# A change to a kernel

A Trainium2 kernel in raw Bass. Each change is traced through the code before it is run; then its result is given, and at the end why.

## The inputs

From the reference program:

~~~python
kernel_name = 'mk_audio_tower_d1_tok_audfeat1024_r4_1b0c00'
~~~

The reference program's inputs, by name, type and shape:

~~~text
x: float32 [16, 375, 256]
L0_tok_W: float32 [256, 768]
L0_tok_b: float32 [256]
L0_attn_Wi: float32 [768, 256]
L0_attn_conv_w: float32 [384, 1, 4]
L0_attn_conv_b: float32 [384]
L0_attn_Wg: float32 [768, 384]
L0_attn_bg: float32 [768]
L0_attn_forget_base: float32 [384]
L0_attn_Wo: float32 [256, 384]
L0_ffn_w1: float32 [1024, 256]
L0_ffn_b1: float32 [1024]
L0_ffn_w2: float32 [256, 1024]
L0_ffn_b2: float32 [256]
~~~

## The kernel

This version passes the check below. Parts that the changes do not touch are left out, as marked.

~~~python
from contextlib import ExitStack
import concourse.bass as bass
from concourse import mybir
ALU = mybir.AluOpType
ACT = mybir.ActivationFunctionType
F32 = mybir.dt.float32
F32R = mybir.dt.float32r
P = 128
NSEQ = 16
T_IN = 375
DIM = 256
SHIFTS = (0, 3, 6)
T = T_IN - SHIFTS[-1]
TP = T + 1
TT = 123
NT = T // TT
KX = DIM // P
HID = 384
KH = HID // P
FF = 1024
KF = FF // P
PART = ((0, 5), (5, 8))
TAPS = 4
NJ = len(SHIFTS) * KX
LN_EPS = 1e-5
BETA_EPS = 1e-6
GATE_C = -8.0
S_CONVW, S_CONVB, S_BG, S_BASE, S_B1 = 0, 12, 15, 21, 24
S_COLS = 32
BANK_FG = (7, 0, 1, 5, 6, 4)
BANK_T2 = (2, 3)
BANK_TOK = (7, 0, 1)
BANK_E = (5, 6, 4, 2, 3, 1, 5, 6)
BANK_T1 = (7, 0)
BANK_U = (7, 0, 1)
BANK_GATE = (2, 3, 4)
BANK_ATT = (5, 6, 4)
BANK_FFN = 2
def need(eng, sem, value):
    if isinstance(value, int) and value <= 0:
        return
    eng.wait_ge(sem, value)
def at(i, k):
    return isinstance(i, int) and i == k
def tower(nc, xT, wtokT, wiT, wgT, woT, w1T, w2T, params, rows, out):
    with ExitStack() as ctx:
        def sb(name, shape, dt=F32):
            return ctx.enter_context(nc.sbuf_tensor(name, shape, dt))
        def sem(name):
            return ctx.enter_context(nc.semaphore(name))
        ps = ctx.enter_context(nc.psum_tensor("ps", [P, 8, 512], F32))
        tok_wh, tok_wl = sb("tok_wh", [P, NJ, DIM], F32R), sb("tok_wl", [P, NJ, DIM], F32R)
        wi_h, wi_l = sb("wi_h", [P, KX, 2 * HID], F32R), sb("wi_l", [P, KX, 2 * HID], F32R)
        wg_h, wg_l = sb("wg_h", [P, KH, 2 * HID], F32R), sb("wg_l", [P, KH, 2 * HID], F32R)
        wo_h, wo_l = sb("wo_h", [P, KH, DIM], F32R), sb("wo_l", [P, KH, DIM], F32R)
        w1_sign = sb("w1_sign", [P, KX, FF], F32R)
        w2_sign = sb("w2_sign", [P, KF, DIM], F32R)
        stage_a, stage_b = sb("stage_a", [P, 2048]), sb("stage_b", [P, 2048])
# ... lines 59 to 63 left out
        decay_c = sb("decay_c", [P, KH])
        sp = sb("sp", [P, 6, KH])
        ident = sb("ident", [P, P])
        ones = sb("ones", [P, P])
        mhalf = sb("mhalf", [P, NT])
        ln_bias = sb("ln_bias", [P, 1])
        x_raw = sb("x_raw", [P, 2, KX, T_IN])
        x_h, x_l = sb("x_h", [P, KX, T_IN], F32R), sb("x_l", [P, KX, T_IN], F32R)
        h = sb("h", [P, 2, NT, DIM])
        outb = sb("outb", [P, 2, NT, DIM])
        ffn_s = sb("ffn_s", [P, NT, DIM])
        xn1, xn2 = sb("xn1", [P, NT, DIM]), sb("xn2", [P, NT, DIM])
# ... lines 76 to 80 left out
        xa_h, xa_l = sb("xa_h", [P, KX, TP], F32R), sb("xa_l", [P, KX, TP], F32R)
# ... lines 82 to 90 left out
        stage_c = g[:, :, :].rearrange("p a b -> p (a b)")[:, 0:KH * 2 * HID]
        g_h, g_l = sb("g_h", [P, KF, T], F32R), sb("g_l", [P, KF, T], F32R)
        in_x = [sem("in_x0"), sem("in_x1")]
        in_tok, in_wi, in_wg, in_wo = sem("in_tok"), sem("in_wi"), sem("in_wg"), sem("in_wo")
        in_w1, in_w2, in_par, in_row = sem("in_w1"), sem("in_w2"), sem("in_par"), sem("in_row")
        out_stored = [sem("out_stored0"), sem("out_stored1")]
        consts_ready, ident_zero, ident_ready, pads_ready = (
            sem("consts_ready"), sem("ident_zero"), sem("ident_ready"), sem("pads_ready"))
        w_hi, w_lo = sem("w_hi"), sem("w_lo")
        sp_step, sp_exp = sem("sp_step"), sem("sp_exp")
        sign_part, signs_ready = sem("sign_part"), sem("signs_ready")
        abs_ready, alpha_sum, alpha_ready = sem("abs_ready"), sem("alpha_sum"), sem("alpha_ready")
        x_hi, x_split = sem("x_hi"), sem("x_split")
        tok_done, h_ready = sem("tok_done"), sem("h_ready")
# ... lines 105 to 107 left out
        xn1_ready, t1_done, xa_hi, xa_lo = sem("xn1_ready"), sem("t1_done"), sem("xa_hi"), sem("xa_lo")
        gi_done = sem("gi_done")
        tap0_ready, taps, u_hi, u_lo = sem("tap0_ready"), sem("taps"), sem("u_hi"), sem("u_lo")
        gate_ready = sem("gate_ready")
        fg_done, tanh_ready = sem("fg_done"), sem("tanh_ready")
# ... lines 113 to 117 left out
        xn2_ready, t2_done, xb_hi, xb_lo = sem("xn2_ready"), sem("t2_done"), sem("xb_hi"), sem("xb_lo")
        ff1_done, g_ready, g_hi, g_lo = sem("ff1_done"), sem("g_ready"), sem("g_hi"), sem("g_lo")
        ffn_done, ffn_scaled, outb_ready, out_ready = (
            sem("ffn_done"), sem("ffn_scaled"), sem("outb_ready"), sem("out_ready"))
        def raw(a):
            return a.bitcast(F32)
        def steps(eng, body):
            for i in (0, 1):
                body(i, i % 2)
            with eng.Fori(1, NSEQ // 2 - 1) as pair:
                body(2 * pair, 0)
                body(2 * pair + 1, 1)
            for i in (NSEQ - 2, NSEQ - 1):
                body(i, i % 2)
        def exists(i):
            return not isinstance(i, int) or 0 <= i < NSEQ
        block = ctx.enter_context(nc.Block())
        @block.sync
        def _(sp_eng):
            def load(n, p):
                need(sp_eng, x_split, n - 1)
                sp_eng.dma_start(x_raw[:, p], xT[n]).then_inc(in_x[p], 16)
            def store(n, p):
                need(sp_eng, out_ready, n + 1)
                sp_eng.dma_start(out[n], outb[0:TT, p]).then_inc(out_stored[p], 16)
            load(0, 0)
            sp_eng.dma_start(stage_a[:, 0:NJ * DIM], wtokT).then_inc(in_tok, 16)
            load(1, 1)
            sp_eng.dma_start(stage_c[:, :], wgT).then_inc(in_wg, 16)
            sp_eng.wait_ge(w_hi, 1)
            sp_eng.wait_ge(w_lo, 1)
            sp_eng.dma_start(stage_a[:, :], w1T).then_inc(in_w1, 16)
            def body(i, p):
                if exists(i + 2):
                    load(i + 2, p)
                if exists(i - 1):
                    store(i - 1, 1 - p)
# ... lines 155 to 159 left out
        def _(pool):
# ... lines 161 to 170 left out
            def split_x(n, p):
                pool.wait_ge(x_hi, n + 1)
                pool.tensor_tensor(x_l[:, :, :], x_raw[:, p], raw(x_h[:, :, :]), ALU.subtract).then_inc(x_split, 1)
            def rsqrt(n, which):
                pool.wait_ge(veps_ready[which], n + 1)
                pool.tensor_tensor(rstd[which][0:TT, :], var_eps[which][0:TT, :], mhalf[0:TT, :],
                                   ALU.pow).then_inc(rstd_ready[which], 1)
            def body(i, p):
                if exists(i + 1):
                    rsqrt(i + 1, 0)
                if exists(i + 2):
                    split_x(i + 2, p)
# ... lines 183 to 188 left out
                if exists(i - 1):
                    finish(i - 1, 1 - p)
            def finish(n, p):
                pool.wait_ge(outb_ready, n + 1)
                pool.wait_ge(ffn_scaled, n + 1)
                pool.tensor_tensor(outb[0:TT, p], outb[0:TT, p], ffn_s[0:TT], ALU.add).then_inc(out_ready, 1)
            split_x(0, 0)
            rsqrt(0, 0)
            split_x(1, 1)
            pool.wait_ge(in_row, 16)
            steps(pool, body)
            finish(NSEQ - 1, (NSEQ - 1) % 2)
        @block.scalar
        def _(act):
            act.dma_start(par[:, :], params).then_inc(in_par, 16)
            act.dma_start(row[:, :, :], rows.partition_broadcast(P)).then_inc(in_row, 16)
            act.dma_start(stage_b[:, 0:KX * 2 * HID], wiT).then_inc(in_wi, 16)
            act.wait_ge(sp_step, 2)
            act.activation(sp[:, 2], sp[:, 1], ACT.Exp, scale=-1.0).then_inc(sp_exp, 1)
            def hi_part(dst, src, arrived):
                act.wait_ge(arrived, 16)
                act.activation(dst, src, ACT.Copy).then_inc(w_hi, 1)
            def x_part(n, p):
                act.wait_ge(in_x[p], 8 * (n - p) + 16)
                need(act, tok_done, 3 * n)
                act.activation(x_h[:, :, :], x_raw[:, p], ACT.Copy).then_inc(x_hi, 1)
            x_part(0, 0)
            hi_part(tok_wh[:, :, :].rearrange("p a b -> p (a b)"), stage_a[:, 0:NJ * DIM], in_tok)
            hi_part(wi_h[:, :, :].rearrange("p a b -> p (a b)"), stage_b[:, 0:KX * 2 * HID], in_wi)
            hi_part(wg_h[:, :, :].rearrange("p a b -> p (a b)"), stage_c[:, :], in_wg)
            def xa_parts(n):
                for c in range(KX):
                    act.wait_ge(t1_done, 2 * n + c + 1)
                    if c == 0:
                        need(act, gi_done, 6 * n)
                    act.activation(xa_h[:, c, 0:T], ps[:, BANK_T1[c], 0:T], ACT.Copy).then_inc(xa_hi, 1)
            def last_tap(n):
                for c in range(KH):
                    act.wait_ge(gi_done, 6 * n + c + 1)
                    if c == 0:
                        need(act, v_ready, n)
                        need(act, u_lo, 3 * n)
                    act.activation(uc[:, c], ps[:, BANK_U[c], 0:T], ACT.Identity,
                                   scale=par[:, S_CONVW + TAPS * c + 3:S_CONVW + TAPS * c + 4],
                                   bias=par[:, S_CONVB + c:S_CONVB + c + 1]).then_inc(tap0_ready, 1)
# ... lines 234 to 239 left out
            def u_parts(n):
                need(act, fg_done, 6 * n)
                for c in range(KH):
                    act.wait_ge(taps, 9 * n + 6 + c + 1)
                    act.activation(u_h[:, c, 0:T], uc[:, c], ACT.Copy).then_inc(u_hi, 1)
# ... lines 245 to 254 left out
            def xb_parts(n):
                for c in range(KX):
                    act.wait_ge(t2_done, 2 * n + c + 1)
                    if c == 0:
                        need(act, ff1_done, 8 * n)
                    act.activation(xb_h[:, c, 0:T], ps[:, BANK_T2[c], 0:T], ACT.Copy).then_inc(xb_hi, 1)
# ... lines 261 to 272 left out
                act.wait_ge(ln_ready, n + 1)
                act.activation(beta[:, :, :], beta[:, :, :], ACT.Exp, scale=0.5).then_inc(beta_ready, 1)
            def ffn_gelu(n, half):
                for c in range(*PART[half]):
                    act.wait_ge(ff1_done, 8 * n + c + 1)
                    if c == PART[half][0]:
                        need(act, g_lo, 2 * n - 1 + half)
                    act.activation(g[:, c], ps[:, BANK_E[c], 0:T], ACT.Gelu, scale=alpha1[:, c:c + 1],
                                   bias=par[:, S_B1 + c:S_B1 + c + 1]).then_inc(g_ready, 1)
            def ffn_hi(n, half):
                a, b = PART[half]
                act.wait_ge(g_ready, 8 * n + b)
                need(act, ffn_done, n)
                act.activation(g_h[:, a:b], g[:, a:b],
                               ACT.Copy).then_inc(g_hi, 1)
            def y_part(n):
                act.wait_ge(y_ready, n + 1)
                need(act, att_done, 3 * n)
                act.activation(y_h[:, :, :], state[:, :, :], ACT.Copy).then_inc(y_hi, 1)
            act.wait_ge(in_par, 16)
            x_part(1, 1)
            xa_parts(0)
            last_tap(0)
            gate_gelu(0, 0)
            u_parts(0)
            act.wait_ge(w_hi, 3)
            act.wait_ge(w_lo, 3)
            act.dma_start(stage_c[:, 0:KH * DIM], woT).then_inc(in_wo, 16)
            act.dma_start(stage_b[:, :], w2T).then_inc(in_w2, 16)
            act.wait_ge(sp_step, 12)
            def body(i, p):
                gates_tanh(i)
                if exists(i - 1):
                    xb_parts(i - 1)
                decays(i)
                if at(i, 1):
                    act.wait_ge(w_lo, 4)
                if at(i, 0):
                    hi_part(wo_h[:, :, :].rearrange("p a b -> p (a b)"), stage_c[:, 0:KH * DIM], in_wo)
                if exists(i - 1):
                    ffn_gelu(i - 1, 0)
                if exists(i + 1):
                    xa_parts(i + 1)
                if exists(i - 1):
                    ffn_hi(i - 1, 0)
                if exists(i - 1):
# ... lines 319 to 327 left out
                    x_part(i + 2, p)
                if exists(i + 1):
                    u_parts(i + 1)
                if at(i, 0):
                    for k, stage in enumerate((stage_a, stage_b)):
                        act.wait_ge(signs_ready, k + 1)
                        act.activation(stage[:, :], stage[:, :], ACT.Abs).then_inc(abs_ready, 1)
                    act.wait_ge(alpha_ready, 2)
            steps(act, body)
            n = NSEQ - 1
            xb_parts(n)
            for half in (0, 1):
                ffn_gelu(n, half)
                ffn_hi(n, half)
        @block.vector
        def _(dve):
            step = [0]
            def sp_op(ins):
                step[0] += 1
                ins.then_inc(sp_step, 1)
                dve.wait_ge(sp_step, step[0])
            dve.wait_ge(in_par, 16)
            base = par[:, S_BASE:S_BASE + KH]
            sp_op(dve.tensor_scalar(sp[:, 0], base, -1.0, None, ALU.mult))
            sp_op(dve.tensor_tensor(sp[:, 1], base, sp[:, 0], ALU.max))
            sp_op(dve.tensor_scalar(half_bg[:, :], par[:, S_BG:S_BG + 2 * KH], 0.5, None, ALU.mult))
            dve.wait_ge(sp_exp, 1)
            sp_op(dve.tensor_scalar(sp[:, 3], sp[:, 2], 2.0, None, ALU.add))
            sp_op(dve.reciprocal(sp[:, 4], sp[:, 3]))
            sp_op(dve.tensor_tensor(sp[:, 2], sp[:, 2], sp[:, 4], ALU.mult))
            sp_op(dve.tensor_tensor(sp[:, 3], sp[:, 2], sp[:, 2], ALU.mult))
            last = 9
            for k in range(last, 0, -1):
                src = sp[:, 4] if k < last else sp[:, 5]
                if k == last:
                    ins = dve.memset(sp[:, 5], 0.0)
                    ins.then_inc(sp_step, 1)
                    step[0] += 1
                    dve.wait_ge(sp_step, step[0])
                sp_op(dve.scalar_tensor_tensor(out=sp[:, 4], in0=src, scalar=1.0 / (2 * k + 1), in1=sp[:, 3],
                                               op0=ALU.add, op1=ALU.mult))
            sp_op(dve.scalar_tensor_tensor(out=sp[:, 4], in0=sp[:, 4], scalar=1.0, in1=sp[:, 2],
                                           op0=ALU.add, op1=ALU.mult))
            sp_op(dve.tensor_scalar(sp[:, 0], base, 0.0, 0.5 * GATE_C, ALU.max, ALU.mult))
            sp_op(dve.scalar_tensor_tensor(out=decay_c[:, :], in0=sp[:, 4], scalar=GATE_C, in1=sp[:, 0],
                                           op0=ALU.mult, op1=ALU.add))
            assert step[0] >= 12
            def lo_part(k, dst, src, hi):
                dve.wait_ge(w_hi, k)
                dve.tensor_tensor(dst, src, raw(hi), ALU.subtract).then_inc(w_lo, 1)
            def flat(a):
                return a[:, :, :].rearrange("p a b -> p (a b)")
            lo_part(1, flat(tok_wl), stage_a[:, 0:NJ * DIM], flat(tok_wh))
            lo_part(2, flat(wi_l), stage_b[:, 0:KX * 2 * HID], flat(wi_h))
            def signs(k, dst, stage, arrived):
                dve.wait_ge(arrived, 16)
                dve.tensor_scalar(dst, stage, 0.0, None, ALU.is_lt).then_inc(sign_part, 1)
                dve.wait_ge(sign_part, k)
                dve.scalar_tensor_tensor(out=dst, in0=stage, scalar=0.0, in1=raw(dst), op0=ALU.is_gt,
                                         op1=ALU.subtract).then_inc(signs_ready, 1)
# ... lines 388 to 412 left out
            def norm(n, p, which, xn, ready, transposed):
                dve.wait_ge(rstd_ready[which], n + 1)
                need(dve, transposed, 2 * n)
                for t in range(NT):
                    dve.tensor_scalar(xn[0:TT, t], h[0:TT, p, t], mean[which][0:TT, t:t + 1],
                                      rstd[which][0:TT, t:t + 1], ALU.subtract, ALU.mult).then_inc(ready, 1)
            def xa_low(n):
                for c in range(KX):
                    dve.wait_ge(xa_hi, 2 * n + c + 1)
                    dve.tensor_tensor(xa_l[:, c, 0:T], ps[:, BANK_T1[c], 0:T], raw(xa_h[:, c, 0:T]),
                                      ALU.subtract).then_inc(xa_lo, 1)
            def conv(n, delays):
                for d in delays:
# ... lines 426 to 434 left out
            def u_low(n):
                for c in range(KH):
                    dve.wait_ge(u_hi, 3 * n + c + 1)
                    dve.tensor_tensor(u_l[:, c, 0:T], uc[:, c], raw(u_h[:, c, 0:T]), ALU.subtract).then_inc(u_lo, 1)
# ... lines 439 to 442 left out
            def xb_low(n):
                for c in range(KX):
                    dve.wait_ge(xb_hi, 2 * n + c + 1)
                    dve.tensor_tensor(xb_l[:, c, 0:T], ps[:, BANK_T2[c], 0:T], raw(xb_h[:, c, 0:T]),
                                      ALU.subtract).then_inc(xb_lo, 1)
            def scale_input(n):
                dve.wait_ge(v_ready, n + 1)
                dve.wait_ge(beta_ready, n + 1)
                dve.tensor_tensor(state[:, :, :], state[:, :, :], beta[:, :, :], ALU.mult).then_inc(xt_ready, 1)
            def recur(n):
                dve.wait_ge(xt_ready, n + 1)
                for c in range(KH):
                    dve.tensor_tensor_scan(state[:, c], decay[:, c], state[:, c], 0.0, ALU.mult,
                                           ALU.add).then_inc(scanned, 1)
            def gated(n, p):
                dve.wait_ge(scanned, 3 * n + 3)
                dve.wait_ge(gate_ready, 3 * n + 3)
                dve.tensor_tensor(state[:, :, :], state[:, :, :], gate[:, p], ALU.mult).then_inc(y_ready, 1)
            def y_low(n):
                dve.wait_ge(y_hi, n + 1)
                dve.tensor_tensor(y_l[:, :, :], state[:, :, :], raw(y_h[:, :, :]), ALU.subtract).then_inc(y_lo, 1)
            def ffn_low(n, half):
                a, b = PART[half]
                dve.wait_ge(g_hi, 2 * n + half + 1)
                dve.tensor_tensor(g_l[:, a:b], g[:, a:b], raw(g_h[:, a:b]), ALU.subtract).then_inc(g_lo, 1)
            def add_att(n, p):
                for t in range(NT):
                    dve.wait_ge(att_done, 3 * n + t + 1)
                    dve.tensor_tensor(h[0:TT, p, t], h[0:TT, p, t], ps[0:TT, BANK_ATT[t], 0:DIM],
                                      ALU.add).then_inc(h2_ready, 1)
                for t in range(NT):
                    dve.wait_ge(h2_ready, 3 * n + t + 1)
                    dve.bn_stats(stats[1][0:TT, t], h[0:TT, p, t]).then_inc(bn_ready[1], 1)
                moments(n, 1)
            def scale_ffn(n):
                dve.wait_ge(ffn_done, n + 1)
                need(dve, out_ready, n)
                prod = ps[0:TT, BANK_FFN:BANK_FFN + 2].rearrange("p b n -> p (b n)")
                for t in range(NT):
                    ins = dve.tensor_tensor(ffn_s[0:TT, t], prod[:, t * DIM:(t + 1) * DIM], alpha2[0:TT, :],
                                            ALU.mult)
                ins.then_inc(ffn_scaled, 1)
            dve.wait_ge(in_row, 16)
            add_tok(0, 0)
            norm(0, 0, 0, xn1, xn1_ready, t1_done)
            xa_low(0)
            lo_part(3, flat(wg_l), stage_c[:, :], flat(wg_h))
            conv(0, (1, 2, 3))
            u_low(0)
            def body(i, p):
                if at(i, 0):
                    signs(1, flat(w1_sign), stage_a[:, :], in_w1)
                input_term(i)
                if exists(i - 1):
                    xb_low(i - 1)
                if exists(i + 1):
                    add_tok(i + 1, 1 - p)
                scale_input(i)
                if exists(i + 1):
                    norm(i + 1, 1 - p, 0, xn1, xn1_ready, t1_done)
                recur(i)
                if exists(i + 1):
                    xa_low(i + 1)
                gated(i, p)
                if exists(i - 1):
                    ffn_low(i - 1, 0)
                if at(i, 0):
                    lo_part(4, flat(wo_l), stage_c[:, 0:KH * DIM], flat(wo_h))
                y_low(i)
                if exists(i + 1):
                    conv(i + 1, (1,))
                if exists(i - 1):
                    ffn_low(i - 1, 1)
                if exists(i + 1):
                    conv(i + 1, (2, 3))
                    u_low(i + 1)
                if at(i, 0):
                    signs(2, flat(w2_sign), stage_b[:, :], in_w2)
                add_att(i, p)
                norm(i, p, 1, xn2, xn2_ready, t2_done)
                if exists(i - 1):
                    scale_ffn(i - 1)
                if at(i, 0):
                    dve.wait_ge(alpha_sum, 1)
                    dve.tensor_scalar(alpha1[:, :], ps[:, 2, 0:2 * KF:2], 1.0 / DIM, None,
                                      ALU.mult).then_inc(alpha_ready, 1)
                    dve.wait_ge(alpha_sum, 2)
                    dve.tensor_scalar(alpha2[:, :], ps[:, 3, 0:DIM], 1.0 / FF, None, ALU.mult).then_inc(alpha_ready, 1)
            steps(dve, body)
            n = NSEQ - 1
            xb_low(n)
            ffn_low(n, 0)
            ffn_low(n, 1)
            scale_ffn(n)
        @block.tensor
        def _(pe):
            def split_product(acc, pairs, first=True, last=True):
                for k, (a, b) in enumerate(pairs):
                    ins = pe.matmul(acc, a, b, start=(first and k == 0), stop=(last and k == len(pairs) - 1))
                return ins
            def A(n):
                pe.wait_ge(x_split, n + 1)
                for t in range(NT):
                    need(pe, tanh_ready, 6 * (n - 1) + t + 1)
                    pairs = []
                    for j in range(NJ):
                        f0 = t * TT + SHIFTS[j // KX]
# ... lines 550 to 552 left out
            def transposes(n, xn, ready, banks, done):
                for t in range(NT):
                    pe.wait_ge(ready, 3 * n + t + 1)
                    for c in range(KX):
                        ins = pe.transpose(ps[:, banks[c], t * TT:(t + 1) * TT], xn[0:TT, t, c * P:(c + 1) * P],
                                           ident[0:TT, 0:TT])
                        if t == NT - 1:
                            ins.then_inc(done, 1)
            def B(n, prev):
                for m in range(2 * KH):
                    held = {2: 5, 3: 3, 4: 4, 5: 2}
                    if exists(prev) and m in held:
                        pe.wait_ge(g_ready, 8 * prev + held[m] + 1)
                    if at(n, 1) and m in (2, 5):
                        pe.wait_ge(tanh_ready, m + 1)
                    bank = BANK_U[m] if m < KH else BANK_GATE[m - KH]
                    f0 = HID + m * P if m < KH else (m - KH) * P
                    for k in range(KX):
                        wh, wl = wi_h[:, k, f0:f0 + P], wi_l[:, k, f0:f0 + P]
                        if m == 0:
                            pe.wait_ge(xa_lo, 2 * n + k + 1)
                        ins = split_product(ps[:, bank, 0:TP], [(wh, xa_h[:, k]), (wl, xa_h[:, k]), (wh, xa_l[:, k])],
                                            k == 0, k == KX - 1)
                    ins.then_inc(gi_done, 1)
            def C(n):
                for m in range(2 * KH):
                    if m >= KH:
                        need(pe, h2_ready, 3 * (n - 1) + (m - KH) + 1)
                    for k in range(KH):
                        wh, wl = wg_h[:, k, m * P:(m + 1) * P], wg_l[:, k, m * P:(m + 1) * P]
                        if m == 0:
                            pe.wait_ge(u_lo, 3 * n + k + 1)
# ... lines 585 to 587 left out
            def D(n, prev):
                pe.wait_ge(y_lo, n + 1)
                for t in range(NT):
# ... lines 591 to 595 left out
                    for k in range(KH):
                        yh, yl = (y[:, k, t * TT:(t + 1) * TT] for y in (y_h, y_l))
                        pairs += [(yh, wo_h[:, k]), (yh, wo_l[:, k]), (yl, wo_h[:, k])]
                    split_product(ps[0:TT, BANK_ATT[t], 0:DIM], pairs).then_inc(att_done, 1)
            def E(n, half):
                for c in range(*PART[half]):
                    if c == 0:
                        pe.wait_ge(xb_lo, 2 * n + 2)
                    if c < 3 and exists(n + 1):
                        pe.wait_ge(tanh_ready, 6 * (n + 1) + 4 + c)
                    if c >= 6:
                        pe.wait_ge(g_ready, 8 * n + c - 5)
                    pairs = []
                    for k in range(KX):
                        w = w1_sign[:, k, c * P:(c + 1) * P]
                        pairs += [(w, xb_h[:, k]), (w, xb_l[:, k])]
                    split_product(ps[:, BANK_E[c], 0:TP], pairs).then_inc(ff1_done, 1)
            def F(n):
                pe.wait_ge(g_lo, 2 * n + 2)
                if exists(n + 2):
                    pe.wait_ge(gate_ready, 3 * (n + 2) + 2)
                prod = ps[0:TT, BANK_FFN:BANK_FFN + 2].rearrange("p b n -> p (b n)")
                for t in range(NT):
                    pairs = []
                    for c in range(KF):
                        pairs += [(gp[:, c, t * TT:(t + 1) * TT], w2_sign[:, c]) for gp in (g_h, g_l)]
                    ins = split_product(prod[:, t * DIM:(t + 1) * DIM], pairs)
                ins.then_inc(ffn_done, 1)
            pe.wait_ge(w_lo, 1)
            A(0)
            pe.wait_ge(ident_ready, 1)
            transposes(0, xn1, xn1_ready, BANK_T1, t1_done)
            pe.wait_ge(w_lo, 2)
            pe.wait_ge(pads_ready, 6)
            B(0, -1)
            pe.wait_ge(w_lo, 3)
            def body(i, p):
                C(i)
                if exists(i - 1):
                    need(pe, ffn_scaled, i - 1)
                    if at(i, 1):
                        pe.wait_ge(alpha_ready, 2)
                    transposes(i - 1, xn2, xn2_ready, BANK_T2, t2_done)
                if exists(i + 1):
                    A(i + 1)
                if exists(i - 1):
                    E(i - 1, 0)
                if exists(i + 1):
                    transposes(i + 1, xn1, xn1_ready, BANK_T1, t1_done)
                if exists(i - 1):
                    E(i - 1, 1)
                if exists(i + 1):
                    B(i + 1, i - 1)
                if at(i, 0):
                    pe.wait_ge(w_lo, 4)
                D(i, i - 1)
                if exists(i - 1):
                    F(i - 1)
                if at(i, 0):
                    pe.wait_ge(gate_ready, 5)
                    pe.wait_ge(consts_ready, 3)
                    for c in range(KF):
                        if c == 0:
                            pe.wait_ge(abs_ready, 1)
                        for k in range(KX):
                            ins = pe.matmul(ps[:, 2, 2 * c:2 * c + 2],
# ... lines 662 to 665 left out
                    for c in range(KF):
                        ins = pe.matmul(ps[:, 3, 0:DIM], ones[:, :], stage_b[:, c * DIM:(c + 1) * DIM],
                                        start=(c == 0), stop=(c == KF - 1))
                    ins.then_inc(alpha_sum, 1)
            steps(pe, body)
            n = NSEQ - 1
            need(pe, ffn_scaled, n)
            transposes(n, xn2, xn2_ready, BANK_T2, t2_done)
            E(n, 0)
            E(n, 1)
            F(n)
def chunked(a, k):
    import numpy as np
    return np.ascontiguousarray(a.reshape(k, P, a.shape[1]).transpose(1, 0, 2).reshape(P, k * a.shape[1]))
def kernel(x, L0_tok_W, L0_tok_b, L0_attn_Wi, L0_attn_conv_w, L0_attn_conv_b, L0_attn_Wg, L0_attn_bg,
# ... lines 681 to 700 left out
    args = [nc.dram_tensor(name, a.shape, F32, kind="ExternalInput").ap() for name, a in arrays.items()]
    out = nc.dram_tensor("out", (NSEQ, T, DIM), F32, kind="ExternalOutput").ap()
# ... lines 703 to 706 left out
~~~

## The check

Each version is built for the chip and then run in the instruction-level simulator with its race detector on. The run must end, and the outputs must be finite and agree with the reference within bounds. A version can fail by a data race, a semaphore race, a deadlock, NaN or inf, wrong values, a read of memory that it has not written, or a refusal by the build. The simulator fills memory that was never written with NaN and refuses most reads of bytes that still belong to an earlier tile.

## Change 1, to the kernel above

~~~diff
--- before.py
+++ after.py
@@ -20,6 +20,7 @@
 FF = 1024
 KF = FF // P
 PART = ((0, 5), (5, 8))
+LAST_PART = ((0, 3), (3, 6), (6, 8))
 TAPS = 4
 NJ = len(SHIFTS) * KX
 LN_EPS = 1e-5
@@ -27,11 +28,13 @@
 GATE_C = -8.0
 S_CONVW, S_CONVB, S_BG, S_BASE, S_B1 = 0, 12, 15, 21, 24
 S_COLS = 32
+SP_STEPS = 20
 BANK_FG = (7, 0, 1, 5, 6, 4)
 BANK_T2 = (2, 3)
 BANK_TOK = (7, 0, 1)
 BANK_E = (5, 6, 4, 2, 3, 1, 5, 6)
 BANK_T1 = (7, 0)
+BANK_T1_FIRST = (5, 6)
 BANK_U = (7, 0, 1)
 BANK_GATE = (2, 3, 4)
 BANK_ATT = (5, 6, 4)
@@ -40,6 +43,8 @@
     if isinstance(value, int) and value <= 0:
         return
     eng.wait_ge(sem, value)
+def parts(n):
+    return LAST_PART if at(n, NSEQ - 1) else PART
 def at(i, k):
     return isinstance(i, int) and i == k
 def tower(nc, xT, wtokT, wiT, wgT, woT, w1T, w2T, params, rows, out):
@@ -67,6 +72,7 @@
         ones = sb("ones", [P, P])
         mhalf = sb("mhalf", [P, NT])
         ln_bias = sb("ln_bias", [P, 1])
+        tok_raw = stage_a[:, 0:NJ * DIM].rearrange("p (j o) -> p j o", j=NJ)
         x_raw = sb("x_raw", [P, 2, KX, T_IN])
         x_h, x_l = sb("x_h", [P, KX, T_IN], F32R), sb("x_l", [P, KX, T_IN], F32R)
         h = sb("h", [P, 2, NT, DIM])
@@ -91,7 +97,8 @@
         stage_c = g[:, :, :].rearrange("p a b -> p (a b)")[:, 0:KH * 2 * HID]
         g_h, g_l = sb("g_h", [P, KF, T], F32R), sb("g_l", [P, KF, T], F32R)
         in_x = [sem("in_x0"), sem("in_x1")]
-        in_tok, in_wi, in_wg, in_wo = sem("in_tok"), sem("in_wi"), sem("in_wg"), sem("in_wo")
+        in_tok = [sem("in_tok0"), sem("in_tok1")]
+        in_wi, in_wg, in_wo = sem("in_wi"), sem("in_wg"), sem("in_wo")
         in_w1, in_w2, in_par, in_row = sem("in_w1"), sem("in_w2"), sem("in_par"), sem("in_row")
         out_stored = [sem("out_stored0"), sem("out_stored1")]
         consts_ready, ident_zero, ident_ready, pads_ready = (
@@ -141,11 +148,14 @@
                 need(sp_eng, out_ready, n + 1)
                 sp_eng.dma_start(out[n], outb[0:TT, p]).then_inc(out_stored[p], 16)
             load(0, 0)
-            sp_eng.dma_start(stage_a[:, 0:NJ * DIM], wtokT).then_inc(in_tok, 16)
+            for k in (0, 1):
+                cols = slice(k * NJ // 2 * DIM, (k + 1) * NJ // 2 * DIM)
+                sp_eng.dma_start(stage_a[:, cols], wtokT[:, cols]).then_inc(in_tok[k], 16)
+            sp_eng.dma_start(stage_b[:, 0:KX * 2 * HID], wiT).then_inc(in_wi, 16)
             load(1, 1)
             sp_eng.dma_start(stage_c[:, :], wgT).then_inc(in_wg, 16)
-            sp_eng.wait_ge(w_hi, 1)
-            sp_eng.wait_ge(w_lo, 1)
+            sp_eng.wait_ge(w_hi, 2)
+            sp_eng.wait_ge(w_lo, 2)
             sp_eng.dma_start(stage_a[:, :], w1T).then_inc(in_w1, 16)
             def body(i, p):
                 if exists(i + 2):
@@ -176,7 +186,7 @@
                 pool.tensor_tensor(rstd[which][0:TT, :], var_eps[which][0:TT, :], mhalf[0:TT, :],
                                    ALU.pow).then_inc(rstd_ready[which], 1)
             def body(i, p):
-                if exists(i + 1):
+                if exists(i + 1) and not at(i, 0):
                     rsqrt(i + 1, 0)
                 if exists(i + 2):
                     split_x(i + 2, p)
@@ -193,16 +203,15 @@
                 pool.wait_ge(ffn_scaled, n + 1)
                 pool.tensor_tensor(outb[0:TT, p], outb[0:TT, p], ffn_s[0:TT], ALU.add).then_inc(out_ready, 1)
             split_x(0, 0)
+            split_x(1, 1)
             rsqrt(0, 0)
-            split_x(1, 1)
+            rsqrt(1, 0)
             pool.wait_ge(in_row, 16)
             steps(pool, body)
-            finish(NSEQ - 1, (NSEQ - 1) % 2)
         @block.scalar
         def _(act):
             act.dma_start(par[:, :], params).then_inc(in_par, 16)
             act.dma_start(row[:, :, :], rows.partition_broadcast(P)).then_inc(in_row, 16)
-            act.dma_start(stage_b[:, 0:KX * 2 * HID], wiT).then_inc(in_wi, 16)
             act.wait_ge(sp_step, 2)
             act.activation(sp[:, 2], sp[:, 1], ACT.Exp, scale=-1.0).then_inc(sp_exp, 1)
             def hi_part(dst, src, arrived):
@@ -213,15 +222,17 @@
                 need(act, tok_done, 3 * n)
                 act.activation(x_h[:, :, :], x_raw[:, p], ACT.Copy).then_inc(x_hi, 1)
             x_part(0, 0)
-            hi_part(tok_wh[:, :, :].rearrange("p a b -> p (a b)"), stage_a[:, 0:NJ * DIM], in_tok)
+            for k in (0, 1):
+                js = slice(k * NJ // 2, (k + 1) * NJ // 2)
+                hi_part(tok_wh[:, js], tok_raw[:, js], in_tok[k])
             hi_part(wi_h[:, :, :].rearrange("p a b -> p (a b)"), stage_b[:, 0:KX * 2 * HID], in_wi)
             hi_part(wg_h[:, :, :].rearrange("p a b -> p (a b)"), stage_c[:, :], in_wg)
-            def xa_parts(n):
+            def xa_parts(n, banks):
                 for c in range(KX):
                     act.wait_ge(t1_done, 2 * n + c + 1)
                     if c == 0:
                         need(act, gi_done, 6 * n)
-                    act.activation(xa_h[:, c, 0:T], ps[:, BANK_T1[c], 0:T], ACT.Copy).then_inc(xa_hi, 1)
+                    act.activation(xa_h[:, c, 0:T], ps[:, banks[c], 0:T], ACT.Copy).then_inc(xa_hi, 1)
             def last_tap(n):
                 for c in range(KH):
                     act.wait_ge(gi_done, 6 * n + c + 1)
@@ -273,14 +284,14 @@
                 act.wait_ge(ln_ready, n + 1)
                 act.activation(beta[:, :, :], beta[:, :, :], ACT.Exp, scale=0.5).then_inc(beta_ready, 1)
             def ffn_gelu(n, half):
-                for c in range(*PART[half]):
+                for c in range(*parts(n)[half]):
                     act.wait_ge(ff1_done, 8 * n + c + 1)
-                    if c == PART[half][0]:
-                        need(act, g_lo, 2 * n - 1 + half)
+                    if c == parts(n)[half][0]:
+                        need(act, g_lo, 2 * n if at(n, NSEQ - 1) else 2 * n - 1 + half)
                     act.activation(g[:, c], ps[:, BANK_E[c], 0:T], ACT.Gelu, scale=alpha1[:, c:c + 1],
                                    bias=par[:, S_B1 + c:S_B1 + c + 1]).then_inc(g_ready, 1)
             def ffn_hi(n, half):
-                a, b = PART[half]
+                a, b = parts(n)[half]
                 act.wait_ge(g_ready, 8 * n + b)
                 need(act, ffn_done, n)
                 act.activation(g_h[:, a:b], g[:, a:b],
@@ -291,28 +302,33 @@
                 act.activation(y_h[:, :, :], state[:, :, :], ACT.Copy).then_inc(y_hi, 1)
             act.wait_ge(in_par, 16)
             x_part(1, 1)
-            xa_parts(0)
+            xa_parts(0, BANK_T1)
+            act.wait_ge(w_hi, 4)
+            act.wait_ge(w_lo, 4)
+            act.dma_start(stage_c[:, 0:KH * DIM], woT).then_inc(in_wo, 16)
+            act.dma_start(stage_b[:, :], w2T).then_inc(in_w2, 16)
             last_tap(0)
             gate_gelu(0, 0)
+            xa_parts(1, BANK_T1_FIRST)
             u_parts(0)
-            act.wait_ge(w_hi, 3)
-            act.wait_ge(w_lo, 3)
-            act.dma_start(stage_c[:, 0:KH * DIM], woT).then_inc(in_wo, 16)
-            act.dma_start(stage_b[:, :], w2T).then_inc(in_w2, 16)
-            act.wait_ge(sp_step, 12)
+            act.wait_ge(sp_step, SP_STEPS)
+            for k, stage in enumerate((stage_a, stage_b)):
+                act.wait_ge(signs_ready, k + 1)
+                act.activation(stage[:, :], stage[:, :], ACT.Abs).then_inc(abs_ready, 1)
             def body(i, p):
                 gates_tanh(i)
                 if exists(i - 1):
                     xb_parts(i - 1)
                 decays(i)
                 if at(i, 1):
-                    act.wait_ge(w_lo, 4)
+                    act.wait_ge(w_lo, 5)
+                    act.wait_ge(alpha_ready, 2)
                 if at(i, 0):
                     hi_part(wo_h[:, :, :].rearrange("p a b -> p (a b)"), stage_c[:, 0:KH * DIM], in_wo)
                 if exists(i - 1):
                     ffn_gelu(i - 1, 0)
-                if exists(i + 1):
-                    xa_parts(i + 1)
+                if exists(i + 1) and not at(i, 0):
+                    xa_parts(i + 1, BANK_T1)
                 if exists(i - 1):
                     ffn_hi(i - 1, 0)
                 if exists(i - 1):
@@ -328,17 +344,12 @@
                     x_part(i + 2, p)
                 if exists(i + 1):
                     u_parts(i + 1)
-                if at(i, 0):
-                    for k, stage in enumerate((stage_a, stage_b)):
-                        act.wait_ge(signs_ready, k + 1)
-                        act.activation(stage[:, :], stage[:, :], ACT.Abs).then_inc(abs_ready, 1)
-                    act.wait_ge(alpha_ready, 2)
             steps(act, body)
             n = NSEQ - 1
             xb_parts(n)
-            for half in (0, 1):
-                ffn_gelu(n, half)
-                ffn_hi(n, half)
+            for part in range(len(parts(n))):
+                ffn_gelu(n, part)
+                ffn_hi(n, part)
         @block.vector
         def _(dve):
             step = [0]
@@ -351,34 +362,37 @@
             sp_op(dve.tensor_scalar(sp[:, 0], base, -1.0, None, ALU.mult))
             sp_op(dve.tensor_tensor(sp[:, 1], base, sp[:, 0], ALU.max))
             sp_op(dve.tensor_scalar(half_bg[:, :], par[:, S_BG:S_BG + 2 * KH], 0.5, None, ALU.mult))
-            dve.wait_ge(sp_exp, 1)
-            sp_op(dve.tensor_scalar(sp[:, 3], sp[:, 2], 2.0, None, ALU.add))
-            sp_op(dve.reciprocal(sp[:, 4], sp[:, 3]))
-            sp_op(dve.tensor_tensor(sp[:, 2], sp[:, 2], sp[:, 4], ALU.mult))
-            sp_op(dve.tensor_tensor(sp[:, 3], sp[:, 2], sp[:, 2], ALU.mult))
-            last = 9
-            for k in range(last, 0, -1):
-                src = sp[:, 4] if k < last else sp[:, 5]
-                if k == last:
-                    ins = dve.memset(sp[:, 5], 0.0)
-                    ins.then_inc(sp_step, 1)
-                    step[0] += 1
-                    dve.wait_ge(sp_step, step[0])
-                sp_op(dve.scalar_tensor_tensor(out=sp[:, 4], in0=src, scalar=1.0 / (2 * k + 1), in1=sp[:, 3],
+            def softplus():
+                dve.wait_ge(sp_exp, 1)
+                sp_op(dve.tensor_scalar(sp[:, 3], sp[:, 2], 2.0, None, ALU.add))
+                sp_op(dve.reciprocal(sp[:, 4], sp[:, 3]))
+                sp_op(dve.tensor_tensor(sp[:, 2], sp[:, 2], sp[:, 4], ALU.mult))
+                sp_op(dve.tensor_tensor(sp[:, 3], sp[:, 2], sp[:, 2], ALU.mult))
+                last = 9
+                for k in range(last, 0, -1):
+                    src = sp[:, 4] if k < last else sp[:, 5]
+                    if k == last:
+                        ins = dve.memset(sp[:, 5], 0.0)
+                        ins.then_inc(sp_step, 1)
+                        step[0] += 1
+                        dve.wait_ge(sp_step, step[0])
+                    sp_op(dve.scalar_tensor_tensor(out=sp[:, 4], in0=src, scalar=1.0 / (2 * k + 1), in1=sp[:, 3],
+                                                   op0=ALU.add, op1=ALU.mult))
+                sp_op(dve.scalar_tensor_tensor(out=sp[:, 4], in0=sp[:, 4], scalar=1.0, in1=sp[:, 2],
                                                op0=ALU.add, op1=ALU.mult))
-            sp_op(dve.scalar_tensor_tensor(out=sp[:, 4], in0=sp[:, 4], scalar=1.0, in1=sp[:, 2],
-                                           op0=ALU.add, op1=ALU.mult))
-            sp_op(dve.tensor_scalar(sp[:, 0], base, 0.0, 0.5 * GATE_C, ALU.max, ALU.mult))
-            sp_op(dve.scalar_tensor_tensor(out=decay_c[:, :], in0=sp[:, 4], scalar=GATE_C, in1=sp[:, 0],
-                                           op0=ALU.mult, op1=ALU.add))
-            assert step[0] >= 12
+                sp_op(dve.tensor_scalar(sp[:, 0], base, 0.0, 0.5 * GATE_C, ALU.max, ALU.mult))
+                sp_op(dve.scalar_tensor_tensor(out=decay_c[:, :], in0=sp[:, 4], scalar=GATE_C, in1=sp[:, 0],
+                                               op0=ALU.mult, op1=ALU.add))
+                assert step[0] == SP_STEPS
             def lo_part(k, dst, src, hi):
                 dve.wait_ge(w_hi, k)
                 dve.tensor_tensor(dst, src, raw(hi), ALU.subtract).then_inc(w_lo, 1)
             def flat(a):
                 return a[:, :, :].rearrange("p a b -> p (a b)")
-            lo_part(1, flat(tok_wl), stage_a[:, 0:NJ * DIM], flat(tok_wh))
-            lo_part(2, flat(wi_l), stage_b[:, 0:KX * 2 * HID], flat(wi_h))
+            for k in (0, 1):
+                js = slice(k * NJ // 2, (k + 1) * NJ // 2)
+                lo_part(k + 1, tok_wl[:, js], tok_raw[:, js], tok_wh[:, js])
+            lo_part(3, flat(wi_l), stage_b[:, 0:KX * 2 * HID], flat(wi_h))
             def signs(k, dst, stage, arrived):
                 dve.wait_ge(arrived, 16)
                 dve.tensor_scalar(dst, stage, 0.0, None, ALU.is_lt).then_inc(sign_part, 1)
@@ -416,10 +430,10 @@
                 for t in range(NT):
                     dve.tensor_scalar(xn[0:TT, t], h[0:TT, p, t], mean[which][0:TT, t:t + 1],
                                       rstd[which][0:TT, t:t + 1], ALU.subtract, ALU.mult).then_inc(ready, 1)
-            def xa_low(n):
+            def xa_low(n, banks):
                 for c in range(KX):
                     dve.wait_ge(xa_hi, 2 * n + c + 1)
-                    dve.tensor_tensor(xa_l[:, c, 0:T], ps[:, BANK_T1[c], 0:T], raw(xa_h[:, c, 0:T]),
+                    dve.tensor_tensor(xa_l[:, c, 0:T], ps[:, banks[c], 0:T], raw(xa_h[:, c, 0:T]),
                                       ALU.subtract).then_inc(xa_lo, 1)
             def conv(n, delays):
                 for d in delays:
@@ -462,7 +476,7 @@
                 dve.wait_ge(y_hi, n + 1)
                 dve.tensor_tensor(y_l[:, :, :], state[:, :, :], raw(y_h[:, :, :]), ALU.subtract).then_inc(y_lo, 1)
             def ffn_low(n, half):
-                a, b = PART[half]
+                a, b = parts(n)[half]
                 dve.wait_ge(g_hi, 2 * n + half + 1)
                 dve.tensor_tensor(g_l[:, a:b], g[:, a:b], raw(g_h[:, a:b]), ALU.subtract).then_inc(g_lo, 1)
             def add_att(n, p):
@@ -485,55 +499,63 @@
             dve.wait_ge(in_row, 16)
             add_tok(0, 0)
             norm(0, 0, 0, xn1, xn1_ready, t1_done)
-            xa_low(0)
-            lo_part(3, flat(wg_l), stage_c[:, :], flat(wg_h))
+            lo_part(4, flat(wg_l), stage_c[:, :], flat(wg_h))
+            add_tok(1, 1)
+            softplus()
+            xa_low(0, BANK_T1)
+            norm(1, 1, 0, xn1, xn1_ready, t1_done)
             conv(0, (1, 2, 3))
             u_low(0)
+            xa_low(1, BANK_T1_FIRST)
+            signs(1, flat(w1_sign), stage_a[:, :], in_w1)
+            signs(2, flat(w2_sign), stage_b[:, :], in_w2)
             def body(i, p):
-                if at(i, 0):
-                    signs(1, flat(w1_sign), stage_a[:, :], in_w1)
                 input_term(i)
-                if exists(i - 1):
-                    xb_low(i - 1)
-                if exists(i + 1):
-                    add_tok(i + 1, 1 - p)
-                scale_input(i)
-                if exists(i + 1):
-                    norm(i + 1, 1 - p, 0, xn1, xn1_ready, t1_done)
-                recur(i)
-                if exists(i + 1):
-                    xa_low(i + 1)
-                gated(i, p)
-                if exists(i - 1):
-                    ffn_low(i - 1, 0)
-                if at(i, 0):
-                    lo_part(4, flat(wo_l), stage_c[:, 0:KH * DIM], flat(wo_h))
-                y_low(i)
-                if exists(i + 1):
-                    conv(i + 1, (1,))
-                if exists(i - 1):
-                    ffn_low(i - 1, 1)
-                if exists(i + 1):
-                    conv(i + 1, (2, 3))
-                    u_low(i + 1)
-                if at(i, 0):
-                    signs(2, flat(w2_sign), stage_b[:, :], in_w2)
-                add_att(i, p)
-                norm(i, p, 1, xn2, xn2_ready, t2_done)
-                if exists(i - 1):
-                    scale_ffn(i - 1)
                 if at(i, 0):
                     dve.wait_ge(alpha_sum, 1)
                     dve.tensor_scalar(alpha1[:, :], ps[:, 2, 0:2 * KF:2], 1.0 / DIM, None,
                                       ALU.mult).then_inc(alpha_ready, 1)
                     dve.wait_ge(alpha_sum, 2)
                     dve.tensor_scalar(alpha2[:, :], ps[:, 3, 0:DIM], 1.0 / FF, None, ALU.mult).then_inc(alpha_ready, 1)
+                if exists(i - 1):
+                    xb_low(i - 1)
+                if exists(i + 1) and not at(i, 0):
+                    add_tok(i + 1, 1 - p)
+                scale_input(i)
+                if exists(i + 1) and not at(i, 0):
+                    norm(i + 1, 1 - p, 0, xn1, xn1_ready, t1_done)
+                recur(i)
+                if exists(i + 1) and not at(i, 0):
+                    xa_low(i + 1, BANK_T1)
+                gated(i, p)
+                if exists(i - 1):
+                    ffn_low(i - 1, 0)
+                if at(i, 0):
+                    lo_part(5, flat(wo_l), stage_c[:, 0:KH * DIM], flat(wo_h))
+                y_low(i)
+                if exists(i + 1):
+                    conv(i + 1, (1,))
+                if exists(i - 1):
+                    ffn_low(i - 1, 1)
+                if exists(i + 1):
+                    conv(i + 1, (2, 3))
+                    u_low(i + 1)
+                if at(i, NSEQ - 1):
+                    scale_ffn(i - 1)
+                add_att(i, p)
+                norm(i, p, 1, xn2, xn2_ready, t2_done)
+                if exists(i - 1) and not at(i, NSEQ - 1):
+                    scale_ffn(i - 1)
             steps(dve, body)
             n = NSEQ - 1
             xb_low(n)
-            ffn_low(n, 0)
-            ffn_low(n, 1)
+            for part in range(len(parts(n))):
+                ffn_low(n, part)
             scale_ffn(n)
+            dve.wait_ge(outb_ready, n + 1)
+            dve.wait_ge(ffn_scaled, n + 1)
+            p = n % 2
+            dve.tensor_tensor(outb[0:TT, p], outb[0:TT, p], ffn_s[0:TT], ALU.add).then_inc(out_ready, 1)
         @block.tensor
         def _(pe):
             def split_product(acc, pairs, first=True, last=True):
@@ -543,7 +565,10 @@
             def A(n):
                 pe.wait_ge(x_split, n + 1)
                 for t in range(NT):
-                    need(pe, tanh_ready, 6 * (n - 1) + t + 1)
+                    if at(n, 1):
+                        pe.wait_ge(h_ready, t + 1)
+                    else:
+                        need(pe, tanh_ready, 6 * (n - 1) + t + 1)
                     pairs = []
                     for j in range(NJ):
                         f0 = t * TT + SHIFTS[j // KX]
@@ -563,8 +588,12 @@
                     held = {2: 5, 3: 3, 4: 4, 5: 2}
                     if exists(prev) and m in held:
                         pe.wait_ge(g_ready, 8 * prev + held[m] + 1)
-                    if at(n, 1) and m in (2, 5):
+                    if at(n, 0) and m == 2:
+                        pe.wait_ge(h_ready, 6)
+                    if at(n, 1) and m in (0, 1, 2, 5):
                         pe.wait_ge(tanh_ready, m + 1)
+                    if at(n, 1) and m == 3:
+                        pe.wait_ge(alpha_ready, 2)
                     bank = BANK_U[m] if m < KH else BANK_GATE[m - KH]
                     f0 = HID + m * P if m < KH else (m - KH) * P
                     for k in range(KX):
@@ -578,6 +607,8 @@
                 for m in range(2 * KH):
                     if m >= KH:
                         need(pe, h2_ready, 3 * (n - 1) + (m - KH) + 1)
+                    if at(n, 0) and m == KH:
+                        pe.wait_ge(xa_lo, 4)
                     for k in range(KH):
                         wh, wl = wg_h[:, k, m * P:(m + 1) * P], wg_l[:, k, m * P:(m + 1) * P]
                         if m == 0:
@@ -598,7 +629,7 @@
                         pairs += [(yh, wo_h[:, k]), (yh, wo_l[:, k]), (yl, wo_h[:, k])]
                     split_product(ps[0:TT, BANK_ATT[t], 0:DIM], pairs).then_inc(att_done, 1)
             def E(n, half):
-                for c in range(*PART[half]):
+                for c in range(*parts(n)[half]):
                     if c == 0:
                         pe.wait_ge(xb_lo, 2 * n + 2)
                     if c < 3 and exists(n + 1):
@@ -611,48 +642,32 @@
                         pairs += [(w, xb_h[:, k]), (w, xb_l[:, k])]
                     split_product(ps[:, BANK_E[c], 0:TP], pairs).then_inc(ff1_done, 1)
             def F(n):
-                pe.wait_ge(g_lo, 2 * n + 2)
                 if exists(n + 2):
                     pe.wait_ge(gate_ready, 3 * (n + 2) + 2)
                 prod = ps[0:TT, BANK_FFN:BANK_FFN + 2].rearrange("p b n -> p (b n)")
                 for t in range(NT):
-                    pairs = []
-                    for c in range(KF):
-                        pairs += [(gp[:, c, t * TT:(t + 1) * TT], w2_sign[:, c]) for gp in (g_h, g_l)]
-                    ins = split_product(prod[:, t * DIM:(t + 1) * DIM], pairs)
+                    for k, (a, b) in enumerate(parts(n)):
+                        if t == 0:
+                            pe.wait_ge(g_lo, 2 * n + k + 1)
+                        pairs = [(gp[:, c, t * TT:(t + 1) * TT], w2_sign[:, c])
+                                 for c in range(a, b) for gp in (g_h, g_l)]
+                        ins = split_product(prod[:, t * DIM:(t + 1) * DIM], pairs, a == 0, b == KF)
                 ins.then_inc(ffn_done, 1)
-            pe.wait_ge(w_lo, 1)
+            pe.wait_ge(w_lo, 2)
             A(0)
+            A(1)
             pe.wait_ge(ident_ready, 1)
+            pe.wait_ge(h_ready, 5)
             transposes(0, xn1, xn1_ready, BANK_T1, t1_done)
-            pe.wait_ge(w_lo, 2)
+            pe.wait_ge(w_lo, 3)
             pe.wait_ge(pads_ready, 6)
             B(0, -1)
-            pe.wait_ge(w_lo, 3)
+            transposes(1, xn1, xn1_ready, BANK_T1_FIRST, t1_done)
+            pe.wait_ge(w_lo, 4)
             def body(i, p):
                 C(i)
-                if exists(i - 1):
-                    need(pe, ffn_scaled, i - 1)
-                    if at(i, 1):
-                        pe.wait_ge(alpha_ready, 2)
-                    transposes(i - 1, xn2, xn2_ready, BANK_T2, t2_done)
-                if exists(i + 1):
-                    A(i + 1)
-                if exists(i - 1):
-                    E(i - 1, 0)
-                if exists(i + 1):
-                    transposes(i + 1, xn1, xn1_ready, BANK_T1, t1_done)
-                if exists(i - 1):
-                    E(i - 1, 1)
-                if exists(i + 1):
-                    B(i + 1, i - 1)
                 if at(i, 0):
-                    pe.wait_ge(w_lo, 4)
-                D(i, i - 1)
-                if exists(i - 1):
-                    F(i - 1)
-                if at(i, 0):
-                    pe.wait_ge(gate_ready, 5)
+                    pe.wait_ge(gate_ready, 2)
                     pe.wait_ge(consts_ready, 3)
                     for c in range(KF):
                         if c == 0:
@@ -667,12 +682,32 @@
                         ins = pe.matmul(ps[:, 3, 0:DIM], ones[:, :], stage_b[:, c * DIM:(c + 1) * DIM],
                                         start=(c == 0), stop=(c == KF - 1))
                     ins.then_inc(alpha_sum, 1)
+                if exists(i - 1):
+                    need(pe, ffn_scaled, i - 1)
+                    transposes(i - 1, xn2, xn2_ready, BANK_T2, t2_done)
+                if exists(i + 1) and not at(i, 0):
+                    A(i + 1)
+                if exists(i - 1):
+                    E(i - 1, 0)
+                if exists(i + 1) and not at(i, 0):
+                    transposes(i + 1, xn1, xn1_ready, BANK_T1, t1_done)
+                if exists(i - 1):
+                    E(i - 1, 1)
+                if exists(i + 1):
+                    B(i + 1, i - 1)
+                if at(i, 0):
+                    pe.wait_ge(w_lo, 5)
+                if at(i, NSEQ - 1):
+                    F(i - 1)
+                D(i, i - 1)
+                if exists(i - 1) and not at(i, NSEQ - 1):
+                    F(i - 1)
             steps(pe, body)
             n = NSEQ - 1
             need(pe, ffn_scaled, n)
             transposes(n, xn2, xn2_ready, BANK_T2, t2_done)
-            E(n, 0)
-            E(n, 1)
+            for part in range(len(parts(n))):
+                E(n, part)
             F(n)
 def chunked(a, k):
     import numpy as np
~~~

### Trace

1. The diff in order.
 - Constants `LAST_PART`, `SP_STEPS = 20`, `BANK_T1_FIRST = (5, 6)`, and helper `parts(n)`.
 - `tok_raw` is a view of stage_a. `in_tok` becomes two semaphores.
 - Sync: two token loads, wiT moved here, w1T now behind w_hi/w_lo 2.
 - Pool: `split_x(1, 1)` and `rsqrt(1, 0)` move to the prelude, and the last `finish` is removed.
 - Scalar: five `w_hi` steps, `xa_parts(1, BANK_T1_FIRST)` and both Abs in the prelude, with three FFN parts for n=15.
 - Vector: `softplus()` and `add_tok(1, 1)`, norm, xa_low and signs for the start move early. Alpha scaling moves, `scale_ffn(14)` precedes `add_att(15)`, and the last output add moves here.
 - Tensor: A(1) and transposes(1) early, new waits in A, B and C, alpha sums after C(0), F(14) before D(15), and F waits per part.

2. Weight staging. ACT increments w_hi for tok0, tok1, wi, wg, wo: 1..5. DVE `lo_part` takes k = 1, 2, 3, 4, 5 in that order. w1T overwrites stage_a after w_hi 2 and w_lo 2, so both halves have been read. w2T and woT are issued behind w_hi 4 and w_lo 4, which cover stage_b and stage_c. With NJ = 6 the halves are columns 0..767 and 768..1535, matching js 0..2 and 3..5. This staging is ordered.

3. Is SP_STEPS right? Before softplus there are 3 steps. Then 4, one memset, 9 series steps and 3 more: 3+4+1+9+3 = 20. The assert holds, and ACT waits for 20 before decays.

4. Does the prelude deadlock? PE: A(0), then A(1) behind x_split 2 and h_ready 1..3. x_split 2 needs x_part(1,1), which needs tok_done 3 from A(0). DVE norm(0) needs rstd_ready 1, and Pool gives it after split_x(1). Then DVE runs add_tok(1), whose body is partly unseen. PE's `pe.wait_ge(h_ready, 5)` is met by it if h_ready rises once per t, as the constants imply. transposes(0) then fills banks 7 and 0. DVE softplus needs sp_exp, which ACT issued early. xa_low(0) follows xa_parts(0), and norm(1) needs t1_done 2. No cycle appears.

5. transposes(1) into banks 5 and 6. ACT runs xa_parts(1) behind t1_done 3 and gi_done 6, so xa_h is no longer read by B(0). DVE reaches u_low(0) first, needing u_parts(0), which sits behind xa_parts(1) on ACT. That needs PE transposes(1), after B(0) and xn1_ready from norm(1), already issued. C(0) writes bank 5 at m=3, behind `pe.wait_ge(xa_lo, 4)`. Both readers are done.

6. Banks for B. B(0) m=2 uses bank 1, whose last reader is add_tok(1) t=2; h_ready 6 covers it. B(1) m=0,1,2,5 uses banks 7,0,1,4, and tanh_ready 1,2,3,6 covers C(0)'s results. m=3,4 use banks 2,3, where alpha sums sit, and alpha_ready 2 closes that.

7. Alpha sums at i=0. gate_ready 2 frees banks 2 and 3 if gate_gelu(0, 0) reads all three gate chunks; its body is left out. Abs waits signs_ready 1 and 2, which DVE issues before body. ACT reads alpha1 first at i=1, after `act.wait_ge(alpha_ready, 2)`.

8. i=15: F(14) precedes D(15). It writes banks 2 and 3; gate(15) reads there were covered by F(13)'s gate_ready 3*15+2 = 47. DVE issues ffn_low(14,1) before scale_ffn(14), which waits ffn_done 15. Neither waits on D(15), so there is no cycle.

9. The last output add on DVE. out_ready then has two writers, Pool to 15 and DVE to 16. Can they reorder? scale_ffn(15) has `need(dve, out_ready, n)` with n=15, so the 15 is in before DVE adds 1. Ordered.

10. FFN parts on a middle trip, n=5, PART (0,5),(5,8). E's chunks 3 and 4 lie in banks 2 and 3 (`BANK_E = (5, 6, 4, 2, 3, 1, 5, 6)`), the very banks F writes (`BANK_FFN = 2`, two banks). The first wait of F is g_lo 11, from ffn_low(5,0) after g_hi 11, which follows `act.wait_ge(g_ready, 8 * n + b)` with b=5, i.e. 45. Gelu 3 and 4 have read banks 2 and 3 by then. The early start of F is sound here.

11. The same for n=15, LAST_PART (0,3),(3,6),(6,8). ACT order: gelu 0..2, ffn_hi part 0 behind g_ready 123, then gelu 3, 4, 5. ffn_low(15,0) waits g_hi 31 and raises g_lo to 31. F(15) at t=0, k=0 waits `g_lo, 2 * n + k + 1` = 31 and then issues a matmul with start into bank 2, columns 0..255. Has gelu 3 read `ps[:, 2, 0:T]`? Its completion is g_ready 124, issued on ACT after ffn_hi part 0.

12. Does another wait on PE supply 124? `exists(17)` is false, so F has no gate wait. E(15) waits g_ready 121 at c=6 and 122 at c=7, nothing higher. ffn_scaled 15 and xb_lo 32 are earlier events. g_lo 31 implies only g_ready 123. The next wait, g_lo 32, would imply gelu 3..5, but it stands after the k=0 matmuls for chunks 0..2. So the PE write of bank 2 and the ACT read of chunk 3 in bank 2 have no order. The removed line `pe.wait_ge(g_lo, 2 * n + 2)` used to cover this with the two-part split. Bank 3 is first written at t=2, after g_lo 33 was awaited at t=0, so only bank 2 is exposed.

13. How would this show? The Trainium skill's PSUM page says a TensorE write and a ScalarE access to one bank and quadrant at once is a collision, whatever the columns. Here the bytes overlap too: columns 0..255 against 0..368. DVE's subtraction over 3*369 elements may give ACT time to finish gelu 3, so values could come out right, but that is elapsed time and no semaphore. A race detector looks for the missing order.

14. Weighing: start-up staging, early transposes, alpha sums and the shared out_ready are closed by printed waits, apart from hidden bodies. The one fault is F(15) opening bank 2 on g_lo 31 while chunk 3 of E(15) may still be unread there. It exists on every run of the last sequence. The forecast is a data race in PSUM bank 2 between the PE matmul and the ACT gelu.

Verdict before the run: it fails with a data race (chance of passing: 7 in 100).

### Result

The version failed with a data race.

~~~text
PsumBankConflict: PSUM bank conflict (core 0): PE WRITE(ps) and the earlier Activation READ(ps) both use PSUM bank 2, partitions 0-31, and nothing orders them: the earlier instruction is Activation instruction #599 and engine PE is only synchronized with Activation instructions through #598.
Prior Instruction I-921 : ACT Activation wait:S[g_lo]>=30 out=[dt.float32@g_set+1107:[[2952, 128], [1, 369]]] in=[dt.float32@ps_set+1024:[[4096, 128], [1, 369]], dt.float32@par_set+27:[[32, 128], [1, 1]], dt.float32@alpha1_set+3:[[8, 128], [1, 1]], 0] func=ActivationFunctionType.Gelu  update:S[g_ready]++1
Current Instruction I-3656 :  PE Matmult wait:S[g_lo]>=31 out=[dt.float32@ps_set+1024:[[4096, 123], [1, 256]]] in=[dt.float32r@w2_sign_set:[[2048, 128], [1, 256]], dt.float32r@g_h_set:[[2952, 128], [1, 123]]] start_tensor_calc=True stop_tensor_calc=False tile_size=(128, 128) tile_position=(0, 0) 
~~~

## Trying a fix

Steps 11 and 12 found this. Activation #599 is the Gelu of chunk 3 (`ps` offset 1024, `alpha1` offset 3, g_lo 30), and PE's g_lo 31 reaches only #598. F(15) must wait for g_ready 124 before its first write; bank 3 is already covered.

~~~diff
--- before.py
+++ after.py
@@ -643,4 +643,6 @@
                     split_product(ps[:, BANK_E[c], 0:TP], pairs).then_inc(ff1_done, 1)
             def F(n):
+                if at(n, NSEQ - 1):
+                    pe.wait_ge(g_ready, 8 * n + 4)
                 if exists(n + 2):
                     pe.wait_ge(gate_ready, 3 * (n + 2) + 2)
~~~

The count 8 * 15 + 4 = 124 is reached when Gelu of chunk 3 completes, so bank 2 has been read before the first matmul of F(15). All of E(15) is issued earlier on PE, and that Gelu waits only for ff1_done and g_lo 30, so no cycle arises. Bank 3 waits behind g_lo 33. What remains is the unreached tail: the scaling, the last add on DVE and the store, whose printed waits look complete. Chance of passing: 90 in 100.

The patched version passed the check.

The pass bears out the missing order, and the trace's doubts about start-up and alpha sums produced no failure in the simulator; the patched version was not run on a chip. The wait is a real order and cures the fault. All the change's moves and its three-part split stay. It gives up only the overlap of F(15)'s opening matmuls with Gelu 3. The increments of `outb_ready` and the last store stand in left-out lines, so for that part of the tail only the pass speaks.

## Why change 1 failed

The deciding rule, from the Trainium skill's PSUM page, is that two engines must be kept apart per bank and quadrant, so the waits before a PE write must cover every earlier access by another engine to that bank and quadrant, not merely the producer of the operand. Before the change, `pe.wait_ge(g_lo, 2 * n + 2)` implied every Gelu of the sequence. On a chip an overlap would raise a collision or overwrite unread sums.

The trace in hindsight. Steps 11 and 12 decided it, and the run of the patched version bears them out.

Step 1 misreads two moves: `split_x(1, 1)` was already in Pool's prelude and only moved ahead of `rsqrt(0, 0)`, and the softplus steps after the first three run later than before, after `add_tok(1, 1)`. Step 10 calls `g_lo` 11 the first wait of F(5), but the `gate_ready` wait for 3*7+2 = 23 comes before it; 11 is the value of its first `g_lo` wait. None of these slips touches the verdict.

Step 4 leaned on the unseen part of `add_tok`, and step 7 on the body of `gate_gelu`. For the alpha sums gate chunks 0 and 1 are enough, since they hold banks 2 and 3. The patched version passes with those lines unchanged, so in the simulator these doubts are settled. The trace named no second fault.

To carry over. When a wait for all parts is split into one wait per part, check which earlier accesses by other engines to the destination's PSUM banks the first, smaller wait still implies, and whether another wait orders the rest. Do this separately for any sequence that has its own split or skips a conditional wait.
